# A change to a kernel

A Trainium2 kernel in raw Bass. Each change is traced through the code before it is run; then its result is given, and at the end why.

## The inputs

From the reference program:

~~~python
kernel_name = 'mk_rec_standalone_d1_rec_r8_0d486d'
~~~

The reference program's inputs, by name, type and shape:

~~~text
r_cont_features: float32 [1024, 20]
r_item_id: int32 [1024]
r_past_interactions: int32 [1024, 10]
r_price_rank: int32 [1024]
r_city: int32 [1024]
r_last_item: int32 [1024]
r_impression_index: int32 [1024]
r_past_interactions_sess: int32 [1024, 30]
r_past_actions_sess: int32 [1024, 30]
r_last_click_item: int32 [1024]
r_last_click_impression: int32 [1024]
r_last_interact_index: int32 [1024]
r_neighbor_prices: float32 [1024, 25]
r_city_platform: int32 [1024]
L0_rec_mask: bool [1024, 10]
L0_rec_emb_item: float32 [62500, 128]
L0_rec_emb_price: float32 [30, 128]
L0_rec_emb_city: float32 [6250, 128]
L0_rec_emb_imp: float32 [30, 128]
L0_rec_emb_act: float32 [10, 128]
L0_rec_emb_cp: float32 [7500, 128]
L0_rec_gru_wih0: float32 [2, 192, 256]
L0_rec_gru_whh0: float32 [2, 192, 64]
L0_rec_gru_bih0: float32 [2, 192]
L0_rec_gru_bhh0: float32 [2, 192]
L0_rec_gru_wih1: float32 [2, 192, 128]
L0_rec_gru_whh1: float32 [2, 192, 64]
L0_rec_gru_bih1: float32 [2, 192]
L0_rec_gru_bhh1: float32 [2, 192]
L0_rec_bn_g: float32 [1920]
L0_rec_bn_b: float32 [1920]
L0_rec_w1: float32 [1852, 1920]
L0_rec_b1: float32 [1852]
L0_rec_w2: float32 [256, 1920]
L0_rec_b2: float32 [256]
L0_rec_wout: float32 [256]
L0_rec_bout: float32 []
~~~

## The kernel

This version passes the check below. Parts that the changes do not touch are left out, as marked.

~~~python
from contextlib import ExitStack
import concourse.bass as bass
from concourse import mybir
ALU = mybir.AluOpType
ACT = mybir.ActivationFunctionType
F32 = mybir.dt.float32
BF16 = mybir.dt.bfloat16
I32 = mybir.dt.int32
U32 = mybir.dt.uint32
P = 128
H = 64
T = 30
B = 1024
BT = B // P
C = 2
CW = B // C
PAIRS = T // 2
PEEL = 1
NPAST = 10
FT = 15
MT = 15
H1 = 1852
N2 = 256
EPS = 1e-5
V_ITEM, V_CITY, V_CP, V_PRICE, V_IMP, V_ACT = 62500, 6250, 7500, 30, 30, 10
SMALL = T + 4
G_ITEM, G_LAST, G_LCI, G_CITY, G_CP, G_POOL = range(6)
# ... lines 28 to 30 left out
N_CONT, N_NEIGH = 20, 25
def rec_kernel(nc, d, out):
    xT_dram = nc.dram_tensor("session_x_T", (T, P, B), F32, kind="Internal").ap()
    h0_dram = nc.dram_tensor("layer0_h_T", (T, P, B), F32, kind="Internal").ap()
    small_dram = nc.dram_tensor("small_ids", (SMALL, B), BF16, kind="Internal").ap()
    ctx = ExitStack()
    with ctx:
        def sb(name, shape, dt=F32):
            return ctx.enter_context(nc.sbuf_tensor(name, shape, dt))
        def sem(name):
            return ctx.enter_context(nc.semaphore(name))
# ... lines 42 to 57 left out
        bn2 = sb("bn2", [P, 2, MT + 1])
        b1 = sb("b1", [P, MT])
        b2 = sb("b2", [P, 2])
        wout = sb("wout", [P, 2])
        bout = sb("bout", [1, 1])
        prime = sb("prime", [1, 12])
        NCOL = T + NPAST + 5
        ids = sb("ids", [P, NCOL * BT], I32)
        ids_ok = sb("ids_ok", [P, NCOL * BT], I32)
        ids_now = sb("ids_now", [P, 2, 2 * BT], I32)
        h = sb("h", [P, C, CW])
        r = sb("r", [P, C, CW])
        z = sb("z", [P, C, CW])
        n = sb("n", [P, C, CW])
        onehot = sb("onehot", [64, 2, B], BF16)
        act_rows = sb("act_rows", [64, 2, B], BF16)
        XH = sb("XH", [P, FT, B])
        E = sb("E", [P, 6, BT, P])
        work = sb("work", [P, MT * B])
        w1r = sb("w1r", [P, 2, FT, P])
        other = sb("other", [P, B])
        mv1 = sb("mv1", [P, FT, 2])
        mv2 = sb("mv2", [P, MT + 1, 2])
        st = sb("st", [P, MT + 1, 2, 6])
        std = sb("std", [P, MT + 1])
        ac = sb("ac", [P, 2, MT + 1])
        tmp = sb("tmp", [P, MT + 1])
        xs = work[:, 0:4 * B].rearrange("p (par f b) -> p par f b", par=2, f=2)
        xe = work[:, 4 * B:8 * B].rearrange("p (par f b) -> p par f b", par=2, f=2)
        ring = work[:, 8 * B:12 * B].rearrange("p (par f t e) -> p par f t e", par=2, f=2, t=BT)
        t_buf = work[:, 12 * B:13 * B].rearrange("p (c b) -> p c b", c=C)
        zh = work[:, 13 * B:14 * B].rearrange("p (c b) -> p c b", c=C)
        h1 = work[:].rearrange("p (m b) -> p m b", m=MT)
        small_i = w1r[0:SMALL, 0, 0:8, :].rearrange("p a b -> p (a b)").bitcast(I32)
        small_f = XH[0:SMALL, 0, :]
        small_g = XH[0:SMALL, 1, :]
# ... lines 94 to 98 left out
        emb_part = XH[0:30, 10, 0:3 * P].bitcast(BF16).rearrange("p (k e n) -> p k e n", k=3, e=2)
        feat_rows = XH[0:90, 6:8, :].rearrange("p a b -> p (a b)").bitcast(BF16).rearrange("p (k b) -> p k b", k=4)
        feat_oh = XH[0:90, 12:14, :].rearrange("p a b -> p (a b)").bitcast(BF16).rearrange("p (k b) -> p k b", k=4)
        eflat = E[:].rearrange("p s t e -> p (s t e)")
        w2s = eflat[:, 0:16 * N2].rearrange("p (k n) -> p k n", k=16)
        h2 = eflat[:, 16 * N2:16 * N2 + 2 * B].rearrange("p (m b) -> p m b", m=2)
        sq = work[:, 0:B]
        srow = work[0:1, B:4 * B].rearrange("p (k b) -> p k b", k=3)
        s_sb = work[0:1, 4 * B:5 * B]
        y = work[0:1, 0:B]
        ps = ctx.enter_context(nc.psum_tensor("ps", [P, 8, CW], F32))
        ps_r, ps_z, ps_xn = ps[:, 0:2, :], ps[:, 2:4, :], ps[:, 4:6, :]
        ps_hn, ps_t = ps[:, 6, :], ps[:, 7, :]
# ... lines 112 to 126 left out
        s_xd = [sem(f"pair_x_stored{i}") for i in range(2)]
# ... lines 128 to 137 left out
        s_ft, s_fe = sem("feature_product"), sem("feature_evacuated")
        s_frow = sem("feature_rows_loaded")
        s_foh = sem("feature_onehots")
        s_fx = sem("feature_vector_ops")
# ... lines 142 to 145 left out
        s_oth2 = sem("other_sums_placed")
        s_c2 = sem("cont_squared")
        s_sqrt = sem("deviation")
        s_app = sem("features_normalised")
        s_w1 = [sem(f"w1_loaded{i}") for i in range(2)]
        s_m1 = sem("dense1_product")
        s_m1e = sem("dense1_relu")
        s_st = sem("dense1_stats")
        s_w2l = sem("w2_loaded")
        s_w2 = sem("w2_scaled")
        s_m2 = sem("dense2_product")
        s_b2 = sem("dense2_bias")
        s_m2e = sem("dense2_relu")
        s_y = sem("logit")
        s_ye = sem("output_ready")
        s_out = sem("output_stored")
        s_tick_pool, s_tick_sp = sem("tick_pool"), sem("tick_sp")
        N_W = 19
        L1N = 2 * T
        def col(j):
            return ids_ok[:, j * BT:(j + 1) * BT]
        block = ctx.enter_context(nc.Block())
        @block.sync
        def _(sp):
# ... lines 170 to 172 left out
            for dst, src in ((ident[:], d["ident"]), (cmp_act[:], d["cmp_act"]), (cmp_emb[:], d["cmp_emb"]),
# ... lines 174 to 176 left out
                             (bn1[:], d["bn1"]), (bn2[:], d["bn2"]), (b1[:], d["b1"]), (b2[:], d["b2"])):
                sp.dma_start(dst, src).then_inc(s_pre_w, 16)
            sp.wait_ge(s_dve, 1)
            for l in range(2):
# ... lines 181 to 190 left out
            def load_x(S, par):
                sp.dma_start(xs[:, par, 0, :], xT_dram[S]).then_inc(s_xs[par], 16)
                sp.dma_start(xs[:, par, 1, :], xT_dram[T - 1 - S]).then_inc(s_xs[par], 16)
            def load_actions(S, par):
                sp.dma_start(act_rows[0:32, par, :], small_dram[S].partition_broadcast(32)).then_inc(s_ar[par], 16)
                sp.dma_start(act_rows[32:64, par, :], small_dram[T - 1 - S].partition_broadcast(32)).then_inc(s_ar[par], 16)
            def load1(S, par):
                sp.dma_start(xs[:, par, 0, :], h0_dram[S]).then_inc(s_xs[par], 16)
                sp.dma_start(xs[:, par, 1, :], h0_dram[T - 1 - S]).then_inc(s_xs[par], 16)
            def store_h(S):
                for c in range(C):
                    sp.wait_ge(s_h, 2 * S + c + 3)
                    sp.dma_start(h0_dram[S, 0:H, c * CW:(c + 1) * CW], h[0:H, c, :]).then_inc(s_hs[c], 16)
                    sp.dma_start(h0_dram[T - 1 - S, H:P, c * CW:(c + 1) * CW], h[H:P, c, :]).then_inc(s_hs[c], 16)
            sp.wait_ge(s_small, 16)
            load_actions(0, 0)
            sp.wait_ge(s_xd[0], 33)
            load_x(0, 0)
            with sp.Fori(0, (T // 2 - PEEL) // 2) as i:
                for u in range(2):
                    S = i * 2 + u
# ... lines 212 to 215 left out
                    store_h(S)
                    sp.wait_ge(s_xd[(u + 1) % 2], (i + (u + 1) // 2) * 32 + 33)
                    load_x(S + 1, (u + 1) % 2)
            sp.wait_ge(s_xd[0], 32 * 8 + 1)
            sp.wait_ge(s_xd[1], 32 * 7 + 1)
            with sp.Fori((T // 2 - PEEL) // 2, T // 2 - 1) as i:
                for u in range(2):
                    S = i * 2 + u
# ... lines 224 to 239 left out
            with sp.Fori(0, T // 2 - 1) as i:
                for u in range(2):
                    S = i * 2 + u
# ... lines 243 to 248 left out
            sp.wait_ge(s_c2, 1)
            sp.dma_start(other[R_CONT:R_CONT + N_CONT, :], d["cont_T"]).then_inc(s_oth, 16)
            sp.dma_start(other[R_NEIGH:R_NEIGH + N_NEIGH, :], d["neigh_T"]).then_inc(s_oth, 16)
            sp.dma_start(wout[:], d["wout"]).then_inc(s_oth, 16)
            sp.dma_start(bout[:], d["bout"]).then_inc(s_oth, 16)
            for m in range(2):
                sp.dma_start(w1r[:, m], d["w1"][m]).then_inc(s_w1[m], 16)
            sp.wait_ge(s_sum, 2)
            for k, row in enumerate((R_SUM2, R_SQ, R_SECOND)):
                sp.dma_start(other[row:row + 1, :], srow[:, k, :]).then_inc(s_oth2, 16)
            sp.wait_ge(s_ft, 6)
            sp.dma_start(w2s, d["w2"]).then_inc(s_w2l, 16)
            with sp.Fori(1, MT // 2) as i:
                for u in range(2):
                    m = i * 2 + u
                    sp.wait_ge(s_m1, m * 2 - 2)
                    sp.dma_start(w1r[:, u], d["w1"][m]).then_inc(s_w1[u], 16)
            sp.wait_ge(s_m1, 2 * (MT - 1) - 2)
            sp.dma_start(w1r[:, 0], d["w1"][MT - 1]).then_inc(s_w1[0], 16)
            sp.wait_ge(s_ye, 1)
            sp.dma_start(out, y).then_inc(s_out, 16)
            sp.wait_ge(s_out, 16)
        @block.gpsimd
        def _(pool):
            pool.wait_ge(s_idok, 3)
            def gather(dst, idx, table, done):
                pool.indirect_dma_start(dst, None, table,
                                        bass.IndirectOffsetOnAxis(ap=idx.bitcast(U32), axis=0)).then_inc(done, 16)
            def gather_pair(j, par, first=False):
                nc.gpsimd.tensor_copy(ids_now[:, par, :], ids_ok[:, bass.ds(j * (2 * BT), 2 * BT)]).then_inc(s_now, 1)
                pool.wait_ge(s_now, j + 1)
                pool.sem_inc(s_tick_pool, 1)
                for f in range(2):
                    for b in range(BT):
                        gather(ring[:, par, f, b, :], ids_now[:, par, f * BT + b:f * BT + b + 1], d["emb_item"],
                               s_gath[par])
            gather_pair(0, 0)
            gather_pair(1, 1)
            with pool.Fori(1, PAIRS // 2) as i:
                for u in range(2):
                    j = i * 2 + u
                    pool.wait_ge(s_t, (j - 1) * 4)
                    gather_pair(j, u)
            pool.wait_ge(s_t, (PAIRS - 2) * 4)
            gather_pair(PAIRS - 1, 0)
            at = T + NPAST
            for slot, table in ((G_ITEM, "emb_item"), (G_LAST, "emb_item"), (G_LCI, "emb_item"),
                                (G_CITY, "emb_city"), (G_CP, "emb_cp")):
                for b in range(BT):
                    gather(E[:, slot, b, :], col(at + slot)[:, b:b + 1], d[table], s_fgath)
            for b in range(BT):
                gather(E[:, G_POOL, b, :], col(T)[:, b:b + 1], d["emb_item"], s_fring)
            pool.wait_ge(s_t, PAIRS * 4)
            with pool.Fori(1, NPAST) as k:
                pool.wait_ge(s_fpool, k)
                nc.gpsimd.tensor_copy(ids_now[:, 1, 0:BT], ids_ok[:, bass.ds((k + T) * BT, BT)]).then_inc(s_fnow, 1)
                pool.wait_ge(s_fnow, k)
                pool.sem_inc(s_tick_pool, 1)
                for b in range(BT):
                    gather(ring[:, 1, 0, b, :], ids_now[:, 1, b:b + 1], d["emb_item"], s_fring)
        @block.tensor
        def _(pe):
            pe.wait_ge(s_pre_w, 16 * N_W)
            pe.wait_ge(s_dve, 5)
            nc.tensor.matmul(ps_hn[0:V_ACT, 0:384], act_T[:], wa[:].rearrange("p f g n -> p (f g n)"),
                             start=True, stop=True).then_inc(s_tabps, 1)
            def transpose_quarter(q, par, w_gath, w_ev):
                if q == 0:
                    pe.wait_ge(s_gath[par], w_gath)
                pe.wait_ge(s_ev, w_ev)
                f, half = q // 2, q % 2
                for k in range(4):
                    last = nc.tensor.transpose(ps_t[:, k * P:(k + 1) * P], ring[:, par, f, 4 * half + k, :], ident[:])
                last.then_inc(s_t, 1)
# ... lines 323 to 335 left out
            def h_product(l, c, N):
                pe.wait_ge(s_h, N + 1 + 2 * l)
                nc.tensor.matmul(ps_r[:, c, :], wh[l][:, 0, :], h[:, c, :], start=False, stop=True,
                                 skip_group_check=True).then_inc(s_pr, 1)
                pe.wait_ge(s_t1, N + 1)
                nc.tensor.matmul(ps_hn, wh[l][:, 2, :], h[:, c, :], start=True, stop=True).then_inc(s_phn, 1)
                nc.tensor.matmul(ps_z[:, c, :], wh[l][:, 1, :], h[:, c, :], start=False, stop=True,
                                 skip_group_check=True).then_inc(s_pz, 1)
# ... lines 344 to 347 left out
            with pe.Fori(0, (T // 2 - PEEL) // 2) as i:
                for u in range(2):
                    S = i * 2 + u
# ... lines 351 to 362 left out
            with pe.Fori((T // 2 - PEEL) // 2, T // 2) as i:
                for u in range(2):
                    S = i * 2 + u
# ... lines 366 to 370 left out
            with pe.Fori(T // 2, T) as i:
                for u in range(2):
                    S = i * 2 + u
                    pe.wait_ge(s_xs[u], (i + 1) * 32)
                    for c in range(C):
                        x_product(1, c, u, S * 2 + c)
                        h_product(1, c, S * 2 + c)
            pe.wait_ge(s_fgath, 16 * BT * 5)
            pe.wait_ge(s_fpool, NPAST)
            pe.wait_ge(s_max, 2 * T + 2)
            for k, (slot, x) in enumerate(FEATURES):
# ... lines 382 to 384 left out
                for half in range(2):
# ... lines 386 to 389 left out
                    else:
                        if k == 6:
                            pe.wait_ge(s_foh, 1)
                        last = nc.tensor.matmul(bank, emb_tab[:, slot, :], feat_oh[:, k - 6, half * CW:(half + 1) * CW],
                                                start=True, stop=True)
                last.then_inc(s_ft, 1)
            pe.wait_ge(s_fe, 10)
            for k in range(6):
# ... lines 398 to 403 left out
                    last = nc.tensor.matmul(ps[0:1, 2 + half, :], ones[:], sq[:, half * CW:(half + 1) * CW],
                                            start=(k == 0), stop=(k == 5))
                last.then_inc(s_sqp, 1)
            pe.wait_ge(s_app, 2)
            def dense1(m, par, w_w1):
                pe.wait_ge(s_w1[par], w_w1)
                for half in range(2):
                    bank = ps[:, 4 + 2 * par + half, :]
                    for k in range(FT):
                        last = nc.tensor.matmul(bank, w1r[:, par, k, :], XH[:, k, half * CW:(half + 1) * CW],
                                                start=(k == 0), stop=(k == FT - 1))
                    last.then_inc(s_m1, 1)
            dense1(0, 0, 16)
            dense1(1, 1, 16)
            with pe.Fori(1, MT // 2) as i:
                for u in range(2):
                    pe.wait_ge(s_m1e, (i * 2 + u - 1) * 2)
                    dense1(i * 2 + u, u, (i + 1) * 16)
            pe.wait_ge(s_m1e, (MT - 2) * 2)
            dense1(MT - 1, 0, 16 * (MT // 2 + 1))
            pe.wait_ge(s_w2, 1)
            for m in range(2):
                for k in range(MT + 1):
                    last = nc.tensor.matmul(ps[:, m, 0:1], w2s[:, k, m * P:(m + 1) * P], std[:, k:k + 1],
                                            start=(k == 0), stop=(k == MT))
            last.then_inc(s_b2, 1)
            pe.wait_ge(s_w2, 2)
            for m in range(2):
                for half in range(2):
                    for k in range(MT + 1):
                        rhs = h1[:, k, half * CW:(half + 1) * CW] if k < MT else other[:, half * CW:(half + 1) * CW]
                        last = nc.tensor.matmul(ps[:, 4 + 2 * m + half, :], w2s[:, k, m * P:(m + 1) * P], rhs,
                                                start=(k == 0), stop=(k == MT))
                    last.then_inc(s_m2, 1)
            pe.wait_ge(s_m2e, 4)
            for half in range(2):
                for m in range(2):
                    last = nc.tensor.matmul(ps[0:1, 2 + half, :], wout[:, m:m + 1], h2[:, m, half * CW:(half + 1) * CW],
                                            start=(m == 0), stop=(m == 1))
            last.then_inc(s_y, 1)
        @block.scalar
        def _(act):
            act.wait_ge(s_pre_w, 16 * N_W)
            act.wait_ge(s_dve, 5)
            def evacuate(j, q, par):
                act.wait_ge(s_t, j * 4 + q + 1)
                nc.scalar.activation(xe[:, par, q // 2, (q % 2) * CW:(q % 2 + 1) * CW], ps_t, ACT.Copy).then_inc(s_ev, 1)
            def store_pair(j, par):
                act.wait_ge(s_ev, j * 4 + 5)
                act.dma_start(xT_dram[j], xe[:, par, 0, :]).then_inc(s_xd[par], 16)
                act.dma_start(xT_dram[T - 1 - j], xe[:, par, 1, :]).then_inc(s_xd[par], 16)
            def gates(l, c, N):
                act.wait_ge(s_pr, N + 1)
                nc.scalar.activation(r[:, c, :], ps_r[:, c, :], ACT.Sigmoid, bias=brz[:, l, 0:1]).then_inc(s_r, 1)
                act.wait_ge(s_pz, N + 1)
                nc.scalar.activation(z[:, c, :], ps_z[:, c, :], ACT.Sigmoid, bias=brz[:, l, 1:2]).then_inc(s_z, 1)
            def new(l, c, N):
                act.wait_ge(s_t2, N + 1)
                nc.scalar.activation(n[:, c, :], t_buf[:, c, :], ACT.Tanh, bias=bih[:, l, 2:3]).then_inc(s_n, 1)
            for j in range(PEEL):
                for q in range(4):
                    evacuate(j, q, j % 2)
                store_pair(j, j % 2)
            with act.Fori(0, (T // 2 - PEEL) // 2) as i:
                for u in range(2):
                    S = i * 2 + u
                    j, jp = S + PEEL, (u + PEEL) % 2
                    act.wait_ge(s_xd[jp], (i + (u + PEEL) // 2) * 32 + 1)
                    evacuate(j, 0, jp)
                    gates(0, 0, S * 2)
# ... lines 474 to 486 left out
            for k, (slot, x) in enumerate(FEATURES):
                act.wait_ge(s_ft, k + 1)
                bk = 2 * (k % 4)
                nc.scalar.activation(XH[:, x, :], ps[:, bk:bk + 2, :].rearrange("p a b -> p (a b)"), ACT.Copy)\
                    .then_inc(s_fe, 1)
            act.wait_ge(s_fe, 10)
            for k in range(6):
                if k:
                    act.wait_ge(s_sqp, k)
                nc.scalar.activation(sq, XH[:, k, :], ACT.Square).then_inc(s_sq, 1)
            act.wait_ge(s_oth, 64)
            nc.scalar.activation(other[R_CONT2:R_CONT2 + N_CONT, :], other[R_CONT:R_CONT + N_CONT, :], ACT.Square)\
                .then_inc(s_c2, 1)
            act.wait_ge(s_fx, 6)
            nc.scalar.activation(tmp[:, 0:FT], tmp[:, 0:FT], ACT.Sqrt).then_inc(s_sqrt, 1)
            act.wait_ge(s_fx, 10)
            for k in range(1, FT, 2):
                last = nc.scalar.activation(XH[:, k, :], XH[:, k, :], ACT.Identity, bias=std[:, k:k + 1],
                                            scale=ac[:, 0, k:k + 1])
            last.then_inc(s_app, 1)
            def relu1(m, par):
                for half in range(2):
                    act.wait_ge(s_m1, m * 2 + half + 1)
                    nc.scalar.activation(h1[:, m, half * CW:(half + 1) * CW], ps[:, 4 + 2 * par + half, :], ACT.Relu,
                                         bias=b1[:, bass.ds(m, 1)]).then_inc(s_m1e, 1)
            act.wait_ge(s_oth2, 48)
            with act.Fori(0, MT // 2) as i:
                for u in range(2):
                    relu1(i * 2 + u, u)
            relu1(MT - 1, 0)
            act.wait_ge(s_fx, 13)
            nc.scalar.activation(tmp[:], tmp[:], ACT.Sqrt).then_inc(s_sqrt, 1)
            act.wait_ge(s_fx, 18)
            for m in range(2):
                for half in range(2):
                    act.wait_ge(s_m2, 2 * m + half + 1)
                    nc.scalar.activation(h2[:, m, half * CW:(half + 1) * CW], ps[:, 4 + 2 * m + half, :], ACT.Relu,
                                         bias=tmp[:, m:m + 1]).then_inc(s_m2e, 1)
            act.wait_ge(s_y, 1)
            nc.scalar.activation(y, ps[0:1, 2:4, :].rearrange("p a b -> p (a b)"), ACT.Sigmoid, bias=bout[:])\
                .then_inc(s_ye, 1)
        @block.vector
        def _(dve):
            V = nc.vector
# ... lines 531 to 535 left out
            V.memset(h[:], 0.0).then_inc(s_h, 2)
            V.memset(prime[:, 0:1], 0.0).then_inc(s_zc, 2)
            V.memset(prime[:, 1:2], 0.0).then_inc(s_t1, 1)
            V.memset(prime[:, 2:3], 0.0).then_inc(s_ev, 1)
            for c in range(C):
                V.memset(prime[:, 6 + c:7 + c], 0.0).then_inc(s_hs[c], 1)
                V.memset(prime[:, 8 + c:9 + c], 0.0).then_inc(s_xd[c], 1)
            V.memset(prime[:, 5:6], 0.0).then_inc(s_fpool, 1)
            V.memset(prime[:, 3:4], 0.0).then_inc(s_px, 2)
            V.memset(XH[:, X_SESS, :], -3.0e38).then_inc(s_max, 2)
            dve.wait_ge(s_ids, 48)
            n_item = (T + NPAST + 3) * BT
            ranges = ((0, n_item, V_ITEM), (n_item, n_item + BT, V_CITY), (n_item + BT, n_item + 2 * BT, V_CP))
            for a, b, v in ranges:
                last = V.tensor_scalar(ids_neg[:, a:b], ids[:, a:b], 0.0, float(v), ALU.is_lt, ALU.mult)
            V.tensor_scalar(small_f, small_i, 0.0, small_lim[:, 0:1], ALU.is_lt, ALU.mult).then_inc(s_idok, 1)
            dve.wait_ge(s_idok, 1)
            V.tensor_tensor(ids_neg, ids[:], ids_neg, ALU.add)
            V.tensor_tensor(small_g, small_i, small_f, ALU.add).then_inc(s_idok, 1)
            dve.wait_ge(s_idok, 2)
            for a, b, v in ranges:
# ... lines 557 to 559 left out
            dve.wait_ge(s_pre_w, 16 * N_W)
            V.tensor_tensor(brz[:], bih[:], bhh[:], ALU.add).then_inc(s_dve, 4)
            dve.wait_ge(s_tabps, 1)
            count = [5]
            def link(ins):
                ins.then_inc(s_dve, 1)
                count[0] += 1
                dve.wait_ge(s_dve, count[0])
            for parts, rest, src in ((part, part_rest, ps_hn[0:V_ACT, 0:384]), (emb_part, emb_rest, emb_s[:])):
# ... lines 569 to 572 left out
                link(V.tensor_copy(parts[:, 2], rest[:, 1]))
            V.memset(prime[:, 4:5], 0.0).then_inc(s_tabps, 1)
            def build_onehot(S, par, w_rows):
                dve.wait_ge(s_ar[par], w_rows)
                dve.wait_ge(s_px, S * 2)
                V.tensor_scalar(onehot[:, par, :], act_rows[:, par, :], cmp_act[:], None, ALU.is_equal).then_inc(s_oh, 1)
            def cell(l, c, N, w_store):
                dve.wait_ge(s_r, N + 1)
# ... lines 581 to 583 left out
                dve.wait_ge(s_t1, N + 2)
                V.tensor_tensor(t_buf[:, c, :], t_buf[:, c, :], ps_xn[:, c, :], ALU.add).then_inc(s_t2, 1)
                dve.wait_ge(s_z, N + 1)
                V.tensor_tensor(zh[:, c, :], z[:, c, :], h[:, c, :], ALU.mult).then_inc(s_zh, 1)
                dve.wait_ge(s_zh, N + 1)
                V.tensor_scalar(z[:, c, :], z[:, c, :], -1.0, 1.0, ALU.mult, ALU.add).then_inc(s_zc, 1)
# ... lines 590 to 597 left out
            with dve.Fori(0, T // 2 - 1) as i:
                for u in range(2):
                    S = i * 2 + u
# ... lines 601 to 611 left out
            def cell_max(c, N):
                cell(1, c, N, None)
                dve.wait_ge(s_h, N + 5)
                dve.wait_ge(s_max, N - (2 * T - 2))
                V.tensor_tensor(XH[:, X_SESS, c * CW:(c + 1) * CW], XH[:, X_SESS, c * CW:(c + 1) * CW],
                                h[:, c, :], ALU.max).then_inc(s_max, 1)
# ... lines 618 to 624 left out
            with dve.Fori(T // 2 + NPAST - 1, T) as i:
                for u in range(2):
                    for c in range(C):
                        cell_max(c, i * 4 + 2 * u + c)
            V.memset(other[:], 0.0).then_inc(s_c2, 1)
            dve.wait_ge(s_frow, 64)
            V.tensor_scalar(feat_oh[:, :, :], feat_rows[:, :, :], cmp_emb[:], None, ALU.is_equal).then_inc(s_foh, 1)
            dve.wait_ge(s_fe, 10)
            dve.wait_ge(s_foh, 1)
            for o, a, b in ((X_INTER, X_ITEM, X_POOL), (X_ILAST, X_ITEM, X_LAST), (X_ILC, X_ITEM, X_LCI),
                            (X_IMPL, X_IMP, X_LII)):
                last = V.tensor_tensor(XH[:, o, :], XH[:, a, :], XH[:, b, :], ALU.mult)
            last.then_inc(s_fx, 1)
            dve.wait_ge(s_sqp, 6)
            V.tensor_copy(s_sb, ps[0:1, 0:2, :].rearrange("p a b -> p (a b)"))
            V.tensor_copy(srow[:, 1, :], ps[0:1, 2:4, :].rearrange("p a b -> p (a b)")).then_inc(s_sum, 1)
            dve.wait_ge(s_sum, 1)
            V.tensor_tensor(srow[:, 0, :], s_sb, s_sb, ALU.mult).then_inc(s_fx, 1)
            dve.wait_ge(s_fx, 2)
            V.tensor_tensor(srow[:, 2, :], srow[:, 0, :], srow[:, 1, :], ALU.subtract).then_inc(s_fx, 1)
            dve.wait_ge(s_fx, 3)
            V.tensor_scalar(srow[:, 2, :], srow[:, 2, :], 0.5, None, ALU.mult).then_inc(s_sum, 1)
            def stats(src, k):
                for half in range(2):
                    last = V.bn_stats(st[:, k, half, :], src[:, half * CW:(half + 1) * CW])
                return last
            def fold(mv, bn, count, w):
                V.tensor_scalar(tmp[:, 0:count], mv[:, 0:count, 1], EPS, None, ALU.add).then_inc(s_fx, 1)
                dve.wait_ge(s_sqrt, 1 if w == 6 else 2)
                V.reciprocal(std[:, 0:count], tmp[:, 0:count]).then_inc(s_fx, 1)
                dve.wait_ge(s_fx, w + 1)
                V.tensor_tensor(ac[:, 0, 0:count], std[:, 0:count], bn[:, 0, 0:count], ALU.mult).then_inc(s_fx, 1)
                dve.wait_ge(s_fx, w + 2)
                V.tensor_tensor(ac[:, 1, 0:count], ac[:, 0, 0:count], mv[:, 0:count, 0], ALU.mult).then_inc(s_fx, 1)
                dve.wait_ge(s_fx, w + 3)
                V.tensor_tensor(std[:, 0:count], bn[:, 1, 0:count], ac[:, 1, 0:count], ALU.subtract).then_inc(s_fx, 1)
            for k in range(FT):
                last = stats(XH[:, k, :], k)
            last.then_inc(s_fx, 1)
            dve.wait_ge(s_fx, 4)
            for k in range(FT):
                last = V.bn_aggr(mv1[:, k, :], st[:, k, :, :].rearrange("p a b -> p (a b)"))
            last.then_inc(s_fx, 1)
            dve.wait_ge(s_fx, 5)
            fold(mv1, bn1, FT, 6)
            dve.wait_ge(s_fx, 10)
            for k in range(0, FT, 2):
                last = V.tensor_scalar(XH[:, k, :], XH[:, k, :], ac[:, 0, k:k + 1], std[:, k:k + 1], ALU.mult, ALU.add)
            last.then_inc(s_app, 1)
            dve.wait_ge(s_oth2, 48)
            dve.wait_ge(s_c2, 2)
            stats(other, MT)
            with dve.Fori(0, MT) as m:
                for half in range(2):
                    dve.wait_ge(s_m1e, m * 2 + half + 1)
                    V.bn_stats(st[:, m, half, :], h1[:, m, half * CW:(half + 1) * CW]).then_inc(s_st, 1)
            dve.wait_ge(s_st, 2 * MT)
            dve.wait_ge(s_app, 2)
            V.memset(prime[:, 6:7], 0.0).then_inc(s_fx, 1)
            dve.wait_ge(s_fx, 11)
            for k in range(MT + 1):
                last = V.bn_aggr(mv2[:, k, :], st[:, k, :, :].rearrange("p a b -> p (a b)"))
            last.then_inc(s_fx, 1)
            dve.wait_ge(s_fx, 12)
            fold(mv2, bn2, MT + 1, 13)
            dve.wait_ge(s_fx, 17)
            V.memset(prime[:, 7:8], 0.0).then_inc(s_w2, 1)
            dve.wait_ge(s_b2, 1)
            V.tensor_tensor(tmp[:, 0:2], ps[:, 0:2, 0], b2[:], ALU.add).then_inc(s_fx, 1)
            for k in range(MT + 1):
                last = V.tensor_scalar(w2s[:, k, :], w2s[:, k, :], ac[:, 0, k:k + 1], None, ALU.mult)
            last.then_inc(s_w2, 1)
FEATURES = ((G_ITEM, X_ITEM), (G_POOL, X_POOL), (G_LAST, X_LAST), (G_LCI, X_LCI), (G_CITY, X_CITY), (G_CP, X_CP),
            (0, X_PRICE), (1, X_IMP), (1, X_LCIMP), (1, X_LII))
def kernel(**a):
# ... lines 700 to 704 left out
    def w(name):
        return v["L0_rec_" + name]
    def tiles(x):
        x = x.reshape(B, -1)
        return x.reshape(BT, P, -1).transpose(1, 2, 0)
    sess = v["r_past_interactions_sess"]
    order = [t for j in range(PAIRS) for t in (j, T - 1 - j)]
    cols = [tiles(sess[:, order]), tiles(v["r_past_interactions"])]
# ... lines 713 to 718 left out
    def wih(x):
        return x.transpose(2, 0, 1).reshape(x.shape[2], 2, 3, H)
    def gates(x0, x1):
        return np.stack([x.reshape(2, 3, H).transpose(0, 2, 1).reshape(P, 3) for x in (x0, x1)], axis=1)
    def other(x, axis):
        x = np.moveaxis(x, axis, 0)
        res = np.zeros((MT * P + P,) + x.shape[1:], x.dtype)
        res[0:H1] = x[N_CONT:N_CONT + H1]
        o = MT * P
        e = N_CONT + H1
        res[o + R_CONT:o + R_CONT + N_CONT] = x[0:N_CONT]
        for k, dst in enumerate((R_SUM2, R_SQ, R_SECOND)):
            res[o + dst] = x[e + k]
        res[o + R_CONT2:o + R_CONT2 + N_CONT] = x[e + 3:e + 3 + N_CONT]
        res[o + R_NEIGH:o + R_NEIGH + N_NEIGH] = x[e + 3 + N_CONT:]
        return res
    w1 = np.zeros((MT * P, FT * P), np.float32)
    w1[0:H1] = w("w1")
    b1 = np.zeros((MT * P,), np.float32)
    b1[0:H1] = w("b1")
    arrays = {
# ... lines 740 to 756 left out
        "emb_cp": w("emb_cp"),
        "bn1": np.stack([w("bn_g"), w("bn_b")]).reshape(2, FT, P).transpose(2, 0, 1),
        "bn2": np.stack([other(w("bn_g"), 0), other(w("bn_b"), 0)]).reshape(2, MT + 1, P).transpose(2, 0, 1),
        "w1": w1.reshape(MT, P, FT, P).transpose(0, 3, 2, 1),
        "b1": b1.reshape(MT, P).T,
        "w2": other(w("w2"), 1).reshape(MT + 1, P, N2).transpose(1, 0, 2),
        "b2": w("b2").reshape(2, P).T,
# ... lines 764 to 770 left out
    aps = {k: nc.dram_tensor("in_" + k, x.shape, mybir.dt.from_np(x.dtype), kind="ExternalInput").ap()
           for k, x in arrays.items()}
    out = nc.dram_tensor("out", (1, B), F32, kind="ExternalOutput").ap()
# ... lines 774 to 777 left out
~~~

## The check

Each version is built for the chip and then run in the instruction-level simulator with its race detector on. The run must end, and the outputs must be finite and agree with the reference within bounds. A version can fail by a data race, a semaphore race, a deadlock, NaN or inf, wrong values, a read of memory that it has not written, or a refusal by the build. The simulator fills memory that was never written with NaN and refuses most reads of bytes that still belong to an earlier tile.

## Change 1, to the kernel above

~~~diff
--- before.py
+++ after.py
@@ -4,6 +4,7 @@
 ALU = mybir.AluOpType
 ACT = mybir.ActivationFunctionType
 F32 = mybir.dt.float32
+F32R = mybir.dt.float32r
 BF16 = mybir.dt.bfloat16
 I32 = mybir.dt.int32
 U32 = mybir.dt.uint32
@@ -15,7 +16,7 @@
 C = 2
 CW = B // C
 PAIRS = T // 2
-PEEL = 1
+PEEL = 3
 NPAST = 10
 FT = 15
 MT = 15
@@ -65,29 +66,40 @@
         ids = sb("ids", [P, NCOL * BT], I32)
         ids_ok = sb("ids_ok", [P, NCOL * BT], I32)
         ids_now = sb("ids_now", [P, 2, 2 * BT], I32)
-        h = sb("h", [P, C, CW])
-        r = sb("r", [P, C, CW])
-        z = sb("z", [P, C, CW])
-        n = sb("n", [P, C, CW])
-        onehot = sb("onehot", [64, 2, B], BF16)
-        act_rows = sb("act_rows", [64, 2, B], BF16)
-        XH = sb("XH", [P, FT, B])
-        E = sb("E", [P, 6, BT, P])
-        work = sb("work", [P, MT * B])
-        w1r = sb("w1r", [P, 2, FT, P])
         other = sb("other", [P, B])
         mv1 = sb("mv1", [P, FT, 2])
-        mv2 = sb("mv2", [P, MT + 1, 2])
-        st = sb("st", [P, MT + 1, 2, 6])
-        std = sb("std", [P, MT + 1])
-        ac = sb("ac", [P, 2, MT + 1])
-        tmp = sb("tmp", [P, MT + 1])
+        st = sb("st", [P, FT, 2, 6])
+        std = sb("std", [P, FT])
+        ac = sb("ac", [P, 2, FT])
+        tmp = sb("tmp", [P, FT])
+        st2 = sb("st2", [P, 2, 2, 6])
+        mv2 = sb("mv2", [P, 2, 2])
+        fold2 = sb("fold2", [P, 2, 5])
+        w2r = sb("w2r", [P, 3, N2])
+        w1r = sb("w1r", [P, 2, FT, P])
+        with nc.sbuf_tensor("XH", [P, FT, B], F32) as XH:
+            pass
+        x_lo = sb("x_lo", [P, FT, B], F32R)
+        with ExitStack() as gru:
+            def gb(name, shape, dt=F32):
+                return gru.enter_context(nc.sbuf_tensor(name, shape, dt))
+            h = gb("h", [P, C, CW])
+            r = gb("r", [P, C, CW])
+            z = gb("z", [P, C, CW])
+            n = gb("n", [P, C, CW])
+            onehot = gb("onehot", [64, 2, B], BF16)
+            act_rows = gb("act_rows", [64, 2, B], BF16)
+            E = gb("E", [P, 6, BT, P])
+            work = gb("work", [P, 14 * B])
+        x_hi = sb("x_hi", [P, FT, B], F32R)
+        h1 = sb("h1", [P, 2, B])
+        w_hi = sb("w_hi", [P, 2, FT, P], F32R)
+        w_lo = sb("w_lo", [P, 2, FT, P], F32R)
         xs = work[:, 0:4 * B].rearrange("p (par f b) -> p par f b", par=2, f=2)
         xe = work[:, 4 * B:8 * B].rearrange("p (par f b) -> p par f b", par=2, f=2)
         ring = work[:, 8 * B:12 * B].rearrange("p (par f t e) -> p par f t e", par=2, f=2, t=BT)
         t_buf = work[:, 12 * B:13 * B].rearrange("p (c b) -> p c b", c=C)
         zh = work[:, 13 * B:14 * B].rearrange("p (c b) -> p c b", c=C)
-        h1 = work[:].rearrange("p (m b) -> p m b", m=MT)
         small_i = w1r[0:SMALL, 0, 0:8, :].rearrange("p a b -> p (a b)").bitcast(I32)
         small_f = XH[0:SMALL, 0, :]
         small_g = XH[0:SMALL, 1, :]
@@ -99,13 +111,11 @@
         emb_part = XH[0:30, 10, 0:3 * P].bitcast(BF16).rearrange("p (k e n) -> p k e n", k=3, e=2)
         feat_rows = XH[0:90, 6:8, :].rearrange("p a b -> p (a b)").bitcast(BF16).rearrange("p (k b) -> p k b", k=4)
         feat_oh = XH[0:90, 12:14, :].rearrange("p a b -> p (a b)").bitcast(BF16).rearrange("p (k b) -> p k b", k=4)
-        eflat = E[:].rearrange("p s t e -> p (s t e)")
-        w2s = eflat[:, 0:16 * N2].rearrange("p (k n) -> p k n", k=16)
-        h2 = eflat[:, 16 * N2:16 * N2 + 2 * B].rearrange("p (m b) -> p m b", m=2)
         sq = work[:, 0:B]
         srow = work[0:1, B:4 * B].rearrange("p (k b) -> p k b", k=3)
         s_sb = work[0:1, 4 * B:5 * B]
-        y = work[0:1, 0:B]
+        h2 = h1
+        y = other[0:1, :]
         ps = ctx.enter_context(nc.psum_tensor("ps", [P, 8, CW], F32))
         ps_r, ps_z, ps_xn = ps[:, 0:2, :], ps[:, 2:4, :], ps[:, 4:6, :]
         ps_hn, ps_t = ps[:, 6, :], ps[:, 7, :]
@@ -148,18 +158,21 @@
         s_sqrt = sem("deviation")
         s_app = sem("features_normalised")
         s_w1 = [sem(f"w1_loaded{i}") for i in range(2)]
+        s_hi, s_lo = sem("w1_high_part"), sem("w1_low_part")
+        s_xhi = sem("x_high_part")
         s_m1 = sem("dense1_product")
         s_m1e = sem("dense1_relu")
-        s_st = sem("dense1_stats")
-        s_w2l = sem("w2_loaded")
-        s_w2 = sem("w2_scaled")
+        s_bn = sem("second_norm_step")
+        s_dev = sem("second_deviation")
+        s_norm = sem("tile_normalised")
+        s_w2 = [sem(f"w2_loaded{i}") for i in range(3)]
         s_m2 = sem("dense2_product")
-        s_b2 = sem("dense2_bias")
         s_m2e = sem("dense2_relu")
         s_y = sem("logit")
         s_ye = sem("output_ready")
         s_out = sem("output_stored")
         s_tick_pool, s_tick_sp = sem("tick_pool"), sem("tick_sp")
+        s_tick_act, s_tick_dve = sem("tick_act"), sem("tick_dve")
         N_W = 19
         L1N = 2 * T
         def col(j):
@@ -256,15 +269,16 @@
             sp.wait_ge(s_sum, 2)
             for k, row in enumerate((R_SUM2, R_SQ, R_SECOND)):
                 sp.dma_start(other[row:row + 1, :], srow[:, k, :]).then_inc(s_oth2, 16)
-            sp.wait_ge(s_ft, 6)
-            sp.dma_start(w2s, d["w2"]).then_inc(s_w2l, 16)
-            with sp.Fori(1, MT // 2) as i:
+            sp.dma_start(w2r[:, 2], d["w2"][:, MT]).then_inc(s_w2[2], 16)
+            for m in range(2):
+                sp.dma_start(w2r[:, m], d["w2"][:, m]).then_inc(s_w2[m], 16)
+            with sp.Fori(0, MT // 2) as i:
                 for u in range(2):
                     m = i * 2 + u
-                    sp.wait_ge(s_m1, m * 2 - 2)
-                    sp.dma_start(w1r[:, u], d["w1"][m]).then_inc(s_w1[u], 16)
-            sp.wait_ge(s_m1, 2 * (MT - 1) - 2)
-            sp.dma_start(w1r[:, 0], d["w1"][MT - 1]).then_inc(s_w1[0], 16)
+                    sp.wait_ge(s_lo, m + 1)
+                    sp.dma_start(w1r[:, u], d["w1"][m + 2]).then_inc(s_w1[u], 16)
+                    sp.wait_ge(s_m2, m + 2)
+                    sp.dma_start(w2r[:, u], d["w2"][:, m + 2]).then_inc(s_w2[u], 16)
             sp.wait_ge(s_ye, 1)
             sp.dma_start(out, y).then_inc(s_out, 16)
             sp.wait_ge(s_out, 16)
@@ -404,41 +418,41 @@
                     last = nc.tensor.matmul(ps[0:1, 2 + half, :], ones[:], sq[:, half * CW:(half + 1) * CW],
                                             start=(k == 0), stop=(k == 5))
                 last.then_inc(s_sqp, 1)
-            pe.wait_ge(s_app, 2)
-            def dense1(m, par, w_w1):
-                pe.wait_ge(s_w1[par], w_w1)
+            def dense1(m, par, w_m1e):
+                pe.wait_ge(s_lo, m + 1)
+                pe.wait_ge(s_m1e, w_m1e)
                 for half in range(2):
                     bank = ps[:, 4 + 2 * par + half, :]
+                    cols = slice(half * CW, (half + 1) * CW)
                     for k in range(FT):
-                        last = nc.tensor.matmul(bank, w1r[:, par, k, :], XH[:, k, half * CW:(half + 1) * CW],
-                                                start=(k == 0), stop=(k == FT - 1))
+                        if isinstance(m, int) and m == 0 and half == 0:
+                            pe.wait_ge(s_app, k + 1)
+                        nc.tensor.matmul(bank, w_lo[:, par, k, :], x_hi[:, k, cols], start=(k == 0), stop=False)
+                        nc.tensor.matmul(bank, w_hi[:, par, k, :], x_lo[:, k, cols], start=False, stop=False)
+                        last = nc.tensor.matmul(bank, w_hi[:, par, k, :], x_hi[:, k, cols], start=False,
+                                                stop=(k == FT - 1))
                     last.then_inc(s_m1, 1)
-            dense1(0, 0, 16)
-            dense1(1, 1, 16)
-            with pe.Fori(1, MT // 2) as i:
-                for u in range(2):
-                    pe.wait_ge(s_m1e, (i * 2 + u - 1) * 2)
-                    dense1(i * 2 + u, u, (i + 1) * 16)
-            pe.wait_ge(s_m1e, (MT - 2) * 2)
-            dense1(MT - 1, 0, 16 * (MT // 2 + 1))
-            pe.wait_ge(s_w2, 1)
-            for m in range(2):
-                for k in range(MT + 1):
-                    last = nc.tensor.matmul(ps[:, m, 0:1], w2s[:, k, m * P:(m + 1) * P], std[:, k:k + 1],
-                                            start=(k == 0), stop=(k == MT))
-            last.then_inc(s_b2, 1)
-            pe.wait_ge(s_w2, 2)
-            for m in range(2):
-                for half in range(2):
-                    for k in range(MT + 1):
-                        rhs = h1[:, k, half * CW:(half + 1) * CW] if k < MT else other[:, half * CW:(half + 1) * CW]
-                        last = nc.tensor.matmul(ps[:, 4 + 2 * m + half, :], w2s[:, k, m * P:(m + 1) * P], rhs,
-                                                start=(k == 0), stop=(k == MT))
-                    last.then_inc(s_m2, 1)
+            def dense2(w_norm, slot, w_w2, rhs, start=False, stop=False):
+                pe.wait_ge(s_norm, w_norm)
+                pe.wait_ge(s_w2[slot], w_w2)
+                for m2 in range(2):
+                    for half in range(2):
+                        last = nc.tensor.matmul(ps[:, 2 * m2 + half, :], w2r[:, slot, m2 * P:(m2 + 1) * P],
+                                                rhs[:, half * CW:(half + 1) * CW], start=start, stop=stop,
+                                                skip_group_check=True)
+                last.then_inc(s_m2, 1)
+            dense1(0, 0, 2)
+            dense2(1, 2, 16, other, start=True)
+            with pe.Fori(0, MT // 2) as i:
+                for u in range(2):
+                    m = i * 2 + u
+                    dense1(m + 1, 1 - u, m * 2 + 2)
+                    dense2(m + 2, u, (i + 1) * 16, h1[:, u, :])
+            dense2(MT + 1, 0, 16 * (MT // 2 + 1), h1[:, 0, :], stop=True)
             pe.wait_ge(s_m2e, 4)
             for half in range(2):
                 for m in range(2):
-                    last = nc.tensor.matmul(ps[0:1, 2 + half, :], wout[:, m:m + 1], h2[:, m, half * CW:(half + 1) * CW],
+                    last = nc.tensor.matmul(ps[0:1, 4 + half, :], wout[:, m:m + 1], h2[:, m, half * CW:(half + 1) * CW],
                                             start=(m == 0), stop=(m == 1))
             last.then_inc(s_y, 1)
         @block.scalar
@@ -461,6 +475,8 @@
                 act.wait_ge(s_t2, N + 1)
                 nc.scalar.activation(n[:, c, :], t_buf[:, c, :], ACT.Tanh, bias=bih[:, l, 2:3]).then_inc(s_n, 1)
             for j in range(PEEL):
+                if j >= 2:
+                    act.wait_ge(s_xd[j % 2], 32 * (j // 2) + 1)
                 for q in range(4):
                     evacuate(j, q, j % 2)
                 store_pair(j, j % 2)
@@ -500,30 +516,44 @@
             act.wait_ge(s_fx, 6)
             nc.scalar.activation(tmp[:, 0:FT], tmp[:, 0:FT], ACT.Sqrt).then_inc(s_sqrt, 1)
             act.wait_ge(s_fx, 10)
-            for k in range(1, FT, 2):
-                last = nc.scalar.activation(XH[:, k, :], XH[:, k, :], ACT.Identity, bias=std[:, k:k + 1],
-                                            scale=ac[:, 0, k:k + 1])
-            last.then_inc(s_app, 1)
+            act.wait_ge(s_oth2, 48)
+            def split_hi(m, par, w_w1, w_m1):
+                act.wait_ge(s_w1[par], w_w1)
+                if w_m1 is not None:
+                    act.wait_ge(s_m1, w_m1)
+                nc.scalar.activation(w_hi[:, par], w1r[:, par], ACT.Copy).then_inc(s_hi, 1)
+            split_hi(0, 0, 16, None)
+            for k in range(FT):
+                nc.scalar.activation(XH[:, k, :], XH[:, k, :], ACT.Identity, bias=std[:, k:k + 1],
+                                     scale=ac[:, 0, k:k + 1]).then_inc(s_xhi, 1)
+                act.wait_ge(s_xhi, 2 * k + 1)
+                nc.scalar.activation(x_hi[:, k, :], XH[:, k, :], ACT.Copy).then_inc(s_xhi, 1)
+            split_hi(1, 1, 16, None)
+            def deviation(par, w_bn):
+                act.wait_ge(s_bn, w_bn)
+                nc.scalar.activation(fold2[:, par, 0:1], fold2[:, par, 0:1], ACT.Sqrt).then_inc(s_dev, 1)
             def relu1(m, par):
+                act.wait_ge(s_m2, m)
                 for half in range(2):
                     act.wait_ge(s_m1, m * 2 + half + 1)
-                    nc.scalar.activation(h1[:, m, half * CW:(half + 1) * CW], ps[:, 4 + 2 * par + half, :], ACT.Relu,
+                    act.sem_inc(s_tick_act, 1)
+                    nc.scalar.activation(h1[:, par, half * CW:(half + 1) * CW], ps[:, 4 + 2 * par + half, :], ACT.Relu,
                                          bias=b1[:, bass.ds(m, 1)]).then_inc(s_m1e, 1)
-            act.wait_ge(s_oth2, 48)
+                deviation(par, m * 7 + 10)
+            deviation(0, 3)
             with act.Fori(0, MT // 2) as i:
                 for u in range(2):
-                    relu1(i * 2 + u, u)
+                    m = i * 2 + u
+                    relu1(m, u)
+                    split_hi(m + 2, u, (i + 2) * 16, m * 2 + 2)
             relu1(MT - 1, 0)
-            act.wait_ge(s_fx, 13)
-            nc.scalar.activation(tmp[:], tmp[:], ACT.Sqrt).then_inc(s_sqrt, 1)
-            act.wait_ge(s_fx, 18)
+            act.wait_ge(s_m2, MT + 1)
             for m in range(2):
                 for half in range(2):
-                    act.wait_ge(s_m2, 2 * m + half + 1)
-                    nc.scalar.activation(h2[:, m, half * CW:(half + 1) * CW], ps[:, 4 + 2 * m + half, :], ACT.Relu,
-                                         bias=tmp[:, m:m + 1]).then_inc(s_m2e, 1)
+                    nc.scalar.activation(h2[:, m, half * CW:(half + 1) * CW], ps[:, 2 * m + half, :], ACT.Relu,
+                                         bias=b2[:, m:m + 1]).then_inc(s_m2e, 1)
             act.wait_ge(s_y, 1)
-            nc.scalar.activation(y, ps[0:1, 2:4, :].rearrange("p a b -> p (a b)"), ACT.Sigmoid, bias=bout[:])\
+            nc.scalar.activation(y, ps[0:1, 4:6, :].rearrange("p a b -> p (a b)"), ACT.Sigmoid, bias=bout[:])\
                 .then_inc(s_ye, 1)
         @block.vector
         def _(dve):
@@ -539,6 +569,7 @@
             V.memset(prime[:, 2:3], 0.0).then_inc(s_ev, 1)
             for c in range(C):
                 V.memset(prime[:, 6 + c:7 + c], 0.0).then_inc(s_hs[c], 1)
+                V.memset(prime[:, 10 + c:11 + c], 0.0).then_inc(s_m1e, 1)
                 V.memset(prime[:, 8 + c:9 + c], 0.0).then_inc(s_xd[c], 1)
             V.memset(prime[:, 5:6], 0.0).then_inc(s_fpool, 1)
             V.memset(prime[:, 3:4], 0.0).then_inc(s_px, 2)
@@ -667,33 +698,46 @@
             last.then_inc(s_fx, 1)
             dve.wait_ge(s_fx, 5)
             fold(mv1, bn1, FT, 6)
-            dve.wait_ge(s_fx, 10)
-            for k in range(0, FT, 2):
-                last = V.tensor_scalar(XH[:, k, :], XH[:, k, :], ac[:, 0, k:k + 1], std[:, k:k + 1], ALU.mult, ALU.add)
-            last.then_inc(s_app, 1)
+            def split_lo(m, par, w_m1):
+                if w_m1 is not None:
+                    dve.wait_ge(s_m1, w_m1)
+                dve.wait_ge(s_hi, m + 1)
+                V.tensor_tensor(w_lo[:, par], w1r[:, par], w_hi[:, par], ALU.subtract).then_inc(s_lo, 1)
+            def normalise(par, m, src, col, at):
+                for half in range(2):
+                    if m is not None:
+                        dve.wait_ge(s_m1e, m * 2 + half + 3)
+                    last = V.bn_stats(st2[:, par, half, :], src[:, half * CW:(half + 1) * CW])
+                last.then_inc(s_bn, 1)
+                dve.wait_ge(s_bn, at + 1)
+                dve.sem_inc(s_tick_dve, 1)
+                V.bn_aggr(mv2[:, par, :], st2[:, par].rearrange("p a b -> p (a b)")).then_inc(s_bn, 1)
+                dve.wait_ge(s_bn, at + 2)
+                V.tensor_scalar(fold2[:, par, 0:1], mv2[:, par, 1:2], EPS, None, ALU.add).then_inc(s_bn, 1)
+                dve.wait_ge(s_dev, 1 if m is None else m + 2)
+                V.reciprocal(fold2[:, par, 1:2], fold2[:, par, 0:1]).then_inc(s_bn, 1)
+                dve.wait_ge(s_bn, at + 4)
+                V.tensor_tensor(fold2[:, par, 2:3], fold2[:, par, 1:2], bn2[:, 0, col], ALU.mult).then_inc(s_bn, 1)
+                dve.wait_ge(s_bn, at + 5)
+                V.tensor_tensor(fold2[:, par, 3:4], fold2[:, par, 2:3], mv2[:, par, 0:1], ALU.mult).then_inc(s_bn, 1)
+                dve.wait_ge(s_bn, at + 6)
+                V.tensor_tensor(fold2[:, par, 4:5], bn2[:, 1, col], fold2[:, par, 3:4], ALU.subtract).then_inc(s_bn, 1)
+                dve.wait_ge(s_bn, at + 7)
+                V.tensor_scalar(src, src, fold2[:, par, 2:3], fold2[:, par, 4:5], ALU.mult, ALU.add).then_inc(s_norm, 1)
             dve.wait_ge(s_oth2, 48)
+            split_lo(0, 0, None)
+            for k in range(FT):
+                dve.wait_ge(s_xhi, 2 * k + 2)
+                V.tensor_tensor(x_lo[:, k, :], XH[:, k, :], x_hi[:, k, :], ALU.subtract).then_inc(s_app, 1)
+            split_lo(1, 1, None)
             dve.wait_ge(s_c2, 2)
-            stats(other, MT)
-            with dve.Fori(0, MT) as m:
-                for half in range(2):
-                    dve.wait_ge(s_m1e, m * 2 + half + 1)
-                    V.bn_stats(st[:, m, half, :], h1[:, m, half * CW:(half + 1) * CW]).then_inc(s_st, 1)
-            dve.wait_ge(s_st, 2 * MT)
-            dve.wait_ge(s_app, 2)
-            V.memset(prime[:, 6:7], 0.0).then_inc(s_fx, 1)
-            dve.wait_ge(s_fx, 11)
-            for k in range(MT + 1):
-                last = V.bn_aggr(mv2[:, k, :], st[:, k, :, :].rearrange("p a b -> p (a b)"))
-            last.then_inc(s_fx, 1)
-            dve.wait_ge(s_fx, 12)
-            fold(mv2, bn2, MT + 1, 13)
-            dve.wait_ge(s_fx, 17)
-            V.memset(prime[:, 7:8], 0.0).then_inc(s_w2, 1)
-            dve.wait_ge(s_b2, 1)
-            V.tensor_tensor(tmp[:, 0:2], ps[:, 0:2, 0], b2[:], ALU.add).then_inc(s_fx, 1)
-            for k in range(MT + 1):
-                last = V.tensor_scalar(w2s[:, k, :], w2s[:, k, :], ac[:, 0, k:k + 1], None, ALU.mult)
-            last.then_inc(s_w2, 1)
+            normalise(0, None, other[:], slice(MT, MT + 1), 0)
+            with dve.Fori(0, MT // 2) as i:
+                for u in range(2):
+                    m = i * 2 + u
+                    normalise(u, m, h1[:, u, :], bass.ds(m, 1), m * 7 + 7)
+                    split_lo(m + 2, u, m * 2 + 2)
+            normalise(0, MT - 1, h1[:, 0, :], slice(MT - 1, MT), 7 * MT)
 FEATURES = ((G_ITEM, X_ITEM), (G_POOL, X_POOL), (G_LAST, X_LAST), (G_LCI, X_LCI), (G_CITY, X_CITY), (G_CP, X_CP),
             (0, X_PRICE), (1, X_IMP), (1, X_LCIMP), (1, X_LII))
 def kernel(**a):
@@ -732,7 +776,7 @@
         res[o + R_CONT2:o + R_CONT2 + N_CONT] = x[e + 3:e + 3 + N_CONT]
         res[o + R_NEIGH:o + R_NEIGH + N_NEIGH] = x[e + 3 + N_CONT:]
         return res
-    w1 = np.zeros((MT * P, FT * P), np.float32)
+    w1 = np.zeros(((MT + 1) * P, FT * P), np.float32)
     w1[0:H1] = w("w1")
     b1 = np.zeros((MT * P,), np.float32)
     b1[0:H1] = w("b1")
@@ -757,7 +801,7 @@
         "emb_cp": w("emb_cp"),
         "bn1": np.stack([w("bn_g"), w("bn_b")]).reshape(2, FT, P).transpose(2, 0, 1),
         "bn2": np.stack([other(w("bn_g"), 0), other(w("bn_b"), 0)]).reshape(2, MT + 1, P).transpose(2, 0, 1),
-        "w1": w1.reshape(MT, P, FT, P).transpose(0, 3, 2, 1),
+        "w1": w1.reshape(MT + 1, P, FT, P).transpose(0, 3, 2, 1),
         "b1": b1.reshape(MT, P).T,
         "w2": other(w("w2"), 1).reshape(MT + 1, P, N2).transpose(1, 0, 2),
         "b2": w("b2").reshape(2, P).T,
~~~

### Trace

1. The diff in order:
- `F32R` added; `PEEL` 1→3, which moves the loop splits from 7 to 6.
- SBUF: `XH` is opened and closed, and `x_lo` is allocated after it. The recurrent buffers, `E` and `work` (14·B) sit in a closed stack, followed by `x_hi`, `h1` (2 slots), `w_hi`, `w_lo`. New `st2`, `fold2`, `w2r`; `mv2` shrinks to `[P, 2, 2]`. `h2 = h1`, `y = other[0:1, :]`.
- Semaphores `s_hi`, `s_lo`, `s_xhi`, `s_bn`, `s_dev`, `s_norm`, `s_w2[3]` and two ticks.
- SP: streams w1 and w2 tiles m+2.
- PE: dense1 as three F32R products in banks 4-7; dense2 accumulates in banks 0-3; logit in banks 4-5.
- ACT: an extra wait in the peel, `split_hi`, `x_hi`, `deviation`, new `relu1`.
- DVE: two primes of `s_m1e`, `split_lo`, `normalise`. Host: w1 padded to 16 tiles.

2. Space. The big old buffers: recurrent 24 KiB, XH 60, E 24, work 60, w1r 15, other 4 = 187. New: other 4, w2r 3, w1r 15, x_lo 60, closed stack 24+24+56 = 104, total 186. The later four need 60+8+15+15 = 98, inside the 104. Total use does not grow.

3. Overlay map, KiB within the stack: h/r/z/n 0-16, onehot/act_rows 16-24, E 24-48, work 48-104. x_hi 0-60, h1 60-68, w_hi 68-83, w_lo 83-98. sq is at 48-52, srow 52-64, s_sb 64-68, xe 64-80, ring 80-96, t_buf 96-100.

4. Can x_hi overwrite srow while its DMAs read it? ACT has `act.wait_ge(s_oth2, 48)` before the first split; three DMAs give exactly 48. sq is last read by PE at `s_sqp` 6, which DVE awaits before `s_sum` and so before `s_fx` 10, awaited by ACT. s_sb is read by the op that gives `s_fx` 2. E and ring are read by transposes, which `s_fe` 10 follows. xe's stores are awaited at `s_xd` 257 and 225 by SP before later loads. t_buf under w_lo is read by ACT's Tanh, and DVE consumes that result in the recurrence before reaching `split_lo`; `cell` is partly left out. No open overlap on printed lines.

5. XH and x_lo share bytes. The DVE line `V.tensor_tensor(x_lo[:, k, :], XH[:, k, :], x_hi[:, k, :], ALU.subtract)` is elementwise in place over one base. ACT's read of XH[k] for x_hi comes first: `dve.wait_ge(s_xhi, 2 * k + 2)`. ACT's own read after write has `act.wait_ge(s_xhi, 2 * k + 1)`. XH addresses are used after its context closes, but no new tensor other than x_lo occupies them.

6. PEEL=3. ACT peel: pairs 0, 1, 2; pair 2 reuses xe[0] and waits `s_xd[0]` ≥ 33, i.e. prime 1 + 32. Loop i=0,u=0: j=3, jp=1, wait (0+1)·32+1 = 33, pair 1 stored. u=1: j=4, jp=0, wait 65, pairs 0 and 2. Last, i=5,u=1: j=14, wait 7·32+1 = 225, pairs 0..12 even. Each store pair is issued only after the previous one of its parity, so counts are not mixed.

7. SP side: first loop S=0..11. S=11 loads x_12 with wait (5+1)·32+33 = 225, pair 12 stored at ACT's S=9. Then 257 and 225: 8 even and 7 odd pairs, all stored by ACT's S=11, whose x_11 is already loaded. No cycle. The PE peel thresholds (lines 344-347) are left out.

8. Does `s_m1e` count right? Two primes give 2. `dense1(0, 0, 2)` passes. Loop: dense1(m+1) waits 2m+2: m=1 → 4, relu(0) done; m=13 → 28, relu(12) done. Those are the readers of the banks about to be rewritten. DVE waits 2m+half+3: m=0 → 3, 4. ACT can increment only after `s_m1`, which PE gives after its wait on 2, so the mixed producers are ordered.

9. Weights. dense1(m) waits `s_lo` ≥ m+1. `split_hi(m + 2, u, (i + 2) * 16, m * 2 + 2)`: the w1 slot has 16 initially plus 16 per trip; i=0 needs 32, i=6 needs 128 = 16+7·16. `s_m1` 2m+2 frees w_hi; DVE uses the same for w_lo and waits `s_hi` m+3. SP overwrites w1r[u] after `s_lo` m+1, which follows `s_hi` m+1. Highest tile is 15, and `(MT + 1) * P` makes 16.

10. w2. SP waits `s_m2` ≥ m+2. dense2 call 1 is `other`, call m+2 is tile m, so slot u is free. PE needs (i+1)·16 for tile m; the last needs 16·8 = 128 = 16+7·16. The final load of w2 tile 15 is unused, and index 15 exists.

11. h1 slots. `relu1` waits `s_m2` ≥ m: for m=2, calls 1 and 2 are done, so tile 0 is consumed. m=14 needs 14, call 14 is tile 12. At the end `act.wait_ge(s_m2, MT + 1)` is 16 = 1+14+1, so h2 may replace h1.

12. `s_bn`: stats, aggr, add, reciprocal, two multiplies, subtract = 7 per call. Offsets: other 0, tile m 7m+7, last 105 = 7·15. ACT waits at+3: 3, 7m+10, last 108. `s_dev`: 1, m+2. `s_norm`: 1, m+2, last 16. Each read of a fresh DVE result has a wait at+1, +2, +4, +5, +6, +7.

13. Cycle? ACT relu(m) blocks in deviation on DVE normalise(m), which needs split_lo(m+1), hence split_hi(m+1), issued in ACT's previous trip or prologue. PE: dense1(m+1) needs only lo(m+1) and relu(m-1), then dense2 of tile m needs norm m+2. SP's load of tile m+3 waits for `s_m2` m+2 and is needed only after dense2 of tile m+1. Progress at every trip.

14. `normalise(0, None)` and then m=0 both use par 0. mv2 and fold2[0:1] were read by ops whose `s_bn` was awaited; fold2[2:3] and [4:5] were last read by the final tensor_scalar, earlier on the same strict FIFO, several dependent waits before the rewrite. ACT's Sqrt was awaited through `s_dev`.

15. PSUM. dense1 starts once per bank at `w_lo`, k=0, and the rest accumulate. dense2 starts banks 0-3 with `other` and adds 15 tiles. The Trainium skill's PSUM page says first_mm clears has_written over the written bank and quadrants only, so dense1's starts in banks 4-7 leave banks 0-3's sums alone. DVE's reads of ps[0:1, 0:4] precede `s_app`. The logit uses banks 4-5 after `s_m2e` 4, after relu(14) read them.

16. Removed waits. The old `s_app` 2 gate became `pe.wait_ge(s_app, k + 1)` in half 0 of tile 0; half 1 and later tiles follow it. `stats(other)` became `normalise` after `s_oth2` 48 and `s_c2` 2. y overwrites other[0] after `s_y`, long after dense2 call 1.

17. Operands and values. Both matmul operands are F32R and written as F32R by ACT and DVE; output is fp32, 512 columns. lo·hi + hi·lo + hi·hi loses only lo·lo. Padded rows have zero gamma and beta and EPS in the variance, so they stay finite. `b2` is the bias in h2. prime has 12 columns and index 11 is used.

18. Weighing. No fault was met. The riskiest new access is x_hi and w_hi over the closed region, closed by ACT's `act.wait_ge(s_oth2, 48)` behind `s_fx` 10. Remaining doubt: handles used after their contexts close, and the left-out PE peel thresholds. The forecast is a pass.

Verdict before the run: it passes the check (chance of passing: 80 in 100).

### Result

The version failed with a semaphore race.

~~~text
SemaphoreRace: The program ends on core 0 but no engine of the core is ordered after these semaphore increments. Wait for each on core 0 before the program ends (a plain Pool drain also waits for Pool's own DMAs):
  semaphore $163 w2_loaded1: SP (I-496) (incremented it to 128)
~~~

## Trying a fix

The message names `w2_loaded1`, that is `s_w2[1]`, raised to 128 by SP's DMA, with nothing ordered after that increment at the program's end. SP loads slot 1 once before the loop and once in each of seven trips, `sp.dma_start(w2r[:, u], d["w2"][:, m + 2])`: 16 + 7·16 = 128. PE waits for slot 1 only inside its loop, at `(i + 1) * 16`, so 112 for tile 13 is its last. The load at m=13 brings tile 15, which no dense2 call reads. Step 10 calls it unused but misses that its completion still needs a wait. Slot 0's 128 is awaited by the last dense2, and w1 tile 15's by `split_hi`. A repair can add a wait for 128; SP, which issued the load and ends with the output store, can take it without splitting the loop.

~~~diff
--- before.py
+++ after.py
@@ -280,4 +280,5 @@
                     sp.wait_ge(s_m2, m + 2)
                     sp.dma_start(w2r[:, u], d["w2"][:, m + 2]).then_inc(s_w2[u], 16)
+            sp.wait_ge(s_w2[1], 16 * (MT // 2 + 1))
             sp.wait_ge(s_ye, 1)
             sp.dma_start(out, y).then_inc(s_out, 16)
~~~

The new wait asks for 16·8 = 128, exactly what slot 1 receives, so it can be met and orders SP after the last increment. It cannot deadlock: the load at m=13 waits only for `s_lo` 14 and `s_m2` 15, neither of which depends on SP's later lines. Only this semaphore was listed, and the report concerns the program's end. What remains is a value error that the first message hid, chiefly from the F32R split, which looks unlikely. Chance of passing: 90 in 100.

The patched version passed the check.

The pass confirms that one wait for 128 on SP gives the surplus load an ordered completion, and the check reported no other fault behind the message; it runs in a simulator, not on a chip. The try's words on tile 15 need one correction: `dense2(1, 2, 16, other, start=True)` reads that tile from slot 2, and what no call reads is the copy brought to slot 1. The fault is cured with one wait, which also makes SP issue the output store only after that load has completed. The unused transfer of tile 15 remains, and the change is kept whole. The padded w1 tile is likewise loaded and split for nothing, but its load is awaited, so it needs no mending.

## Why change 1 failed

By the check's message, a DMA's semaphore increment such as this one must have something ordered after it before the program ends. SP's closing `sp.wait_ge(s_out, 16)` covers another DMA only: the Trainium skill's DMA page says completion is not FIFO per issuing engine. Before the change, the w1 refill stopped at the last tile used, and PE awaited that load. No instruction reads slot 1 afterwards, so this run's output was not at risk; harm on a chip is unclear.

The trace in hindsight. Step 10 fell short, though its counts hold. It stopped at "The final load of w2 tile 15 is unused, and index 15 exists", as if an unread load needed nothing more. It checked whether each PE wait could be met, but not whether the last increment of each slot had something ordered after it.

Step 10 did close the sum for slot 0, and step 9 found the wait for the padded w1 tile; the same sum for slot 1 of w2 would have shown the gap.

Step 18's "No fault was met" falls with step 10. Its doubts about handles and the PE peel were not what the check reported, and the patched version passed with both untouched.

To carry over. When a refill loop is made uniform by prefetching one tile past the last one used, sum the increments of each slot's semaphore and find a wait for that final total before the program ends. Any DMA, also one whose data no instruction reads, needs its completion ordered before the program ends.
